# Second layernorm's normalisation moved from the vector to the scalar engine, and latent pooling of hT moved to gpsimd

A Trainium2 kernel in raw Bass, reviewed for correctness before it was run.

## The reference

~~~python
import numpy as np
import jax
import jax.numpy as jnp
def _softmax(x, axis=-1):
    return jax.nn.softmax(x, axis=axis)
def _gelu(x):
    return jax.nn.gelu(x, approximate=True)
def _silu(x):
    return jax.nn.silu(x)
def _sigmoid(x):
    return jax.nn.sigmoid(x)
def _layernorm(x, axis=-1, eps=1e-05):
    m = jnp.mean(x, axis=axis, keepdims=True)
    v = jnp.var(x, axis=axis, keepdims=True)
    return (x - m) / jnp.sqrt(v + eps)
def _scatter_add(tgt, idx, src, axis=0):
    return tgt.at[idx].add(src)
def _segment_sum(src, seg, n):
    return jax.ops.segment_sum(src, seg, n)
kernel_name = 'mk_adaln_d1_jaxref_r8_09df8c'
def setup_inputs(seed: int=0):
    np.random.seed(seed)
    _w = jnp.asarray
    def _L0_attn_setup():
        import jax, jax.numpy as jnp
        import numpy as np
        D_MODEL = 128
        N_HEADS = 16
        LATENT_HEADS = 8
        LATENT_DIM = 64
        N_LATENTS = 64
        WINDOW = 32
        HEAD_DIM = D_MODEL // N_HEADS
        LAT_HD = LATENT_DIM // LATENT_HEADS
        B, S = (2, 512)
        def _pool_to_latents(x):
            Bx, Sx, C = x.shape
            chunk = max(1, Sx // N_LATENTS)
            return x.reshape(Bx, N_LATENTS, chunk, C).mean(axis=2)
        def _local_window_attn(Q, K, V):
            Bx, H, Sx, D = Q.shape
            W = WINDOW
            nb = Sx // W
            Qb = Q.reshape(Bx, H, nb, W, D)
            Kp = jnp.pad(K, ((0, 0), (0, 0), (W, 0), (0, 0))).reshape(Bx, H, nb + 1, W, D)
            Vp = jnp.pad(V, ((0, 0), (0, 0), (W, 0), (0, 0))).reshape(Bx, H, nb + 1, W, D)
            Kw = jnp.concatenate([Kp[:, :, :-1], Kp[:, :, 1:]], axis=3)
            Vw = jnp.concatenate([Vp[:, :, :-1], Vp[:, :, 1:]], axis=3)
            i = jnp.arange(W)[:, None]
            j = jnp.arange(2 * W)[None, :]
            base = (j > i) & (j <= i + W)
            blk0 = (jnp.arange(nb) > 0)[:, None, None] | (j >= W)[None, :, :]
            mask = base[None, :, :] & blk0
            sc = jnp.einsum('bhnid,bhnjd->bhnij', Qb, Kw) / np.sqrt(D).astype(np.float32)
            sc = jnp.where(mask[None, None], sc, -jnp.inf)
            p = jax.nn.softmax(sc, axis=-1)
            out = jnp.einsum('bhnij,bhnjd->bhnid', p, Vw)
            return out.reshape(Bx, H, Sx, D)
        key = jax.random.key(seed)
        ks = jax.random.split(key, 11)
        std = 0.02
        w = lambda k, shp: jax.random.normal(k, shp, jnp.float32) * std
        return {'x': jax.random.normal(ks[0], (B, S, D_MODEL), jnp.float32), 'wq': w(ks[1], (D_MODEL, D_MODEL)), 'wk': w(ks[2], (D_MODEL, D_MODEL)), 'wv': w(ks[3], (D_MODEL, D_MODEL)), 'wgq': w(ks[4], (D_MODEL, LATENT_DIM)), 'wgk': w(ks[5], (D_MODEL, LATENT_DIM)), 'wgv': w(ks[6], (D_MODEL, LATENT_DIM)), 'r_out_w': w(ks[7], (LATENT_DIM, D_MODEL)), 'gate_local_w': w(ks[8], (N_HEADS, HEAD_DIM)), 'gate_remote_w': w(ks[9], (N_HEADS, HEAD_DIM)), 'w_out': w(ks[10], (D_MODEL, D_MODEL))}
    _L0_attn_in = _L0_attn_setup()
    def _L0_ffn_setup():
        import jax, jax.numpy as jnp
        import numpy as np
        B, S, H, F, E = (8, 256, 128, 512, 8)
        INIT_LAMBDA = 0.2
        key = jax.random.key(seed)
        ks = jax.random.split(key, 12)
        std = 0.02
        return {'hidden_states': jax.random.normal(ks[0], (B, S, H), jnp.float32), 'gate_w1': jax.random.normal(ks[1], (H, H), jnp.float32) * 0.01, 'gate_b1': jnp.zeros((H,), jnp.float32), 'gate_w2': jax.random.normal(ks[2], (E, H), jnp.float32) * 0.01, 'gate_b2': jnp.full((E,), INIT_LAMBDA, jnp.float32), 'W1': jax.random.normal(ks[3], (F, H), jnp.float32) * std, 'b1': jax.random.normal(ks[4], (F,), jnp.float32) * std, 'W2': jax.random.normal(ks[5], (H, F), jnp.float32) * std, 'b2': jax.random.normal(ks[6], (H,), jnp.float32) * std, 'TW1': jax.random.normal(ks[7], (E, F, H), jnp.float32) * std, 'Tb1': jax.random.normal(ks[8], (E, F), jnp.float32) * std, 'TW2': jax.random.normal(ks[9], (E, H, F), jnp.float32) * std, 'Tb2': jax.random.normal(ks[10], (E, H), jnp.float32) * std}
    _L0_ffn_in = _L0_ffn_setup()
    _L0_c = _w((lambda *s: np.random.randn(*s).astype(np.float32) * 0.05)(32, 128))
    _L0_wmod = _w((lambda *s: np.random.randn(*s).astype(np.float32) * 0.05)(128, 6 * 128) * 128 ** (-0.5))
    _d = {'L0_attn_x': _L0_attn_in['x'], 'L0_attn_wq': _L0_attn_in['wq'], 'L0_attn_wk': _L0_attn_in['wk'], 'L0_attn_wv': _L0_attn_in['wv'], 'L0_attn_wgq': _L0_attn_in['wgq'], 'L0_attn_wgk': _L0_attn_in['wgk'], 'L0_attn_wgv': _L0_attn_in['wgv'], 'L0_attn_r_out_w': _L0_attn_in['r_out_w'], 'L0_attn_gate_local_w': _L0_attn_in['gate_local_w'], 'L0_attn_gate_remote_w': _L0_attn_in['gate_remote_w'], 'L0_attn_w_out': _L0_attn_in['w_out'], 'L0_ffn_gate_w1': _L0_ffn_in['gate_w1'], 'L0_ffn_gate_b1': _L0_ffn_in['gate_b1'], 'L0_ffn_gate_w2': _L0_ffn_in['gate_w2'], 'L0_ffn_gate_b2': _L0_ffn_in['gate_b2'], 'L0_ffn_W1': _L0_ffn_in['W1'], 'L0_ffn_b1': _L0_ffn_in['b1'], 'L0_ffn_W2': _L0_ffn_in['W2'], 'L0_ffn_b2': _L0_ffn_in['b2'], 'L0_ffn_TW1': _L0_ffn_in['TW1'], 'L0_ffn_Tb1': _L0_ffn_in['Tb1'], 'L0_ffn_TW2': _L0_ffn_in['TW2'], 'L0_ffn_Tb2': _L0_ffn_in['Tb2'], 'L0_c': _L0_c, 'L0_wmod': _L0_wmod}
    _x0 = _d['L0_attn_x']
    _d['L0_attn_x'] = jax.random.normal(jax.random.fold_in(jax.random.key(seed), 1), (32, 256, 128), dtype=_x0.dtype)
    del _x0
    return _d
def reference(L0_attn_x, L0_attn_wq, L0_attn_wk, L0_attn_wv, L0_attn_wgq, L0_attn_wgk, L0_attn_wgv, L0_attn_r_out_w, L0_attn_gate_local_w, L0_attn_gate_remote_w, L0_attn_w_out, L0_ffn_gate_w1, L0_ffn_gate_b1, L0_ffn_gate_w2, L0_ffn_gate_b2, L0_ffn_W1, L0_ffn_b1, L0_ffn_W2, L0_ffn_b2, L0_ffn_TW1, L0_ffn_Tb1, L0_ffn_TW2, L0_ffn_Tb2, L0_c, L0_wmod):
    def _L0_attn_ref(x, wq, wk, wv, wgq, wgk, wgv, r_out_w, gate_local_w, gate_remote_w, w_out):
        import jax, jax.numpy as jnp
        import numpy as np
        D_MODEL = 128
        N_HEADS = 16
        LATENT_HEADS = 8
        LATENT_DIM = 64
        N_LATENTS = 64
        WINDOW = 32
        HEAD_DIM = D_MODEL // N_HEADS
        LAT_HD = LATENT_DIM // LATENT_HEADS
        B, S = (2, 512)
        def _pool_to_latents(x):
            Bx, Sx, C = x.shape
            chunk = max(1, Sx // N_LATENTS)
            return x.reshape(Bx, N_LATENTS, chunk, C).mean(axis=2)
        def _local_window_attn(Q, K, V):
            Bx, H, Sx, D = Q.shape
            W = WINDOW
            nb = Sx // W
            Qb = Q.reshape(Bx, H, nb, W, D)
            Kp = jnp.pad(K, ((0, 0), (0, 0), (W, 0), (0, 0))).reshape(Bx, H, nb + 1, W, D)
            Vp = jnp.pad(V, ((0, 0), (0, 0), (W, 0), (0, 0))).reshape(Bx, H, nb + 1, W, D)
            Kw = jnp.concatenate([Kp[:, :, :-1], Kp[:, :, 1:]], axis=3)
            Vw = jnp.concatenate([Vp[:, :, :-1], Vp[:, :, 1:]], axis=3)
            i = jnp.arange(W)[:, None]
            j = jnp.arange(2 * W)[None, :]
            base = (j > i) & (j <= i + W)
            blk0 = (jnp.arange(nb) > 0)[:, None, None] | (j >= W)[None, :, :]
            mask = base[None, :, :] & blk0
            sc = jnp.einsum('bhnid,bhnjd->bhnij', Qb, Kw) / np.sqrt(D).astype(np.float32)
            sc = jnp.where(mask[None, None], sc, -jnp.inf)
            p = jax.nn.softmax(sc, axis=-1)
            out = jnp.einsum('bhnij,bhnjd->bhnid', p, Vw)
            return out.reshape(Bx, H, Sx, D)
        Bx, Sx, _ = x.shape
        chunk = max(1, Sx // N_LATENTS)
        Q = (x @ wq).reshape(Bx, Sx, N_HEADS, HEAD_DIM).transpose(0, 2, 1, 3)
        K = (x @ wk).reshape(Bx, Sx, N_HEADS, HEAD_DIM).transpose(0, 2, 1, 3)
        V = (x @ wv).reshape(Bx, Sx, N_HEADS, HEAD_DIM).transpose(0, 2, 1, 3)
        local = _local_window_attn(Q, K, V)
        GQ = (x @ wgq).reshape(Bx, Sx, LATENT_HEADS, LAT_HD).transpose(0, 2, 1, 3)
        GK = _pool_to_latents(x @ wgk).reshape(Bx, N_LATENTS, LATENT_HEADS, LAT_HD).transpose(0, 2, 1, 3)
        GV = _pool_to_latents(x @ wgv).reshape(Bx, N_LATENTS, LATENT_HEADS, LAT_HD).transpose(0, 2, 1, 3)
        lsc = jnp.einsum('bhsd,bhnd->bhsn', GQ, GK) / np.sqrt(LAT_HD).astype(np.float32)
        lmask = jnp.arange(N_LATENTS)[None, :] <= (jnp.arange(Sx) // chunk)[:, None]
        lsc = jnp.where(lmask[None, None], lsc, -jnp.inf)
        lp = jax.nn.softmax(lsc, axis=-1)
        rem = jnp.einsum('bhsn,bhnd->bhsd', lp, GV)
        rem = rem.transpose(0, 2, 1, 3).reshape(Bx, Sx, LATENT_DIM) @ r_out_w
        rem = rem.reshape(Bx, Sx, N_HEADS, HEAD_DIM).transpose(0, 2, 1, 3)
        gl = jax.nn.sigmoid(jnp.einsum('bhsd,hd->bhs', Q, gate_local_w))[..., None]
        gr = jax.nn.sigmoid(jnp.einsum('bhsd,hd->bhs', Q, gate_remote_w))[..., None]
        out = gl * local + gr * rem
        out = out.transpose(0, 2, 1, 3).reshape(Bx, Sx, D_MODEL)
        return out @ w_out
    def _L0_ffn_ref(hidden_states, gate_w1, gate_b1, gate_w2, gate_b2, W1, b1, W2, b2, TW1, Tb1, TW2, Tb2):
        import jax, jax.numpy as jnp
        import numpy as np
        B, S, H, F, E = (8, 256, 128, 512, 8)
        INIT_LAMBDA = 0.2
        x = hidden_states
        h = jax.nn.relu(jnp.einsum('bsh,oh->bso', x, gate_w1) + gate_b1)
        g = jnp.einsum('bso,eo->bse', h, gate_w2) + gate_b2
        g = g.mean(axis=1)
        mW1 = W1 + jnp.einsum('be,efh->bfh', g, TW1)
        mb1 = b1 + g @ Tb1
        mW2 = W2 + jnp.einsum('be,ehf->bhf', g, TW2)
        mb2 = b2 + g @ Tb2
        u = jax.nn.gelu(jnp.einsum('bsh,bfh->bsf', x, mW1) + mb1[:, None, :])
        out = jnp.einsum('bsf,bhf->bsh', u, mW2) + mb2[:, None, :]
        return out
    x = L0_attn_x
    mod = (_silu(L0_c) @ L0_wmod).reshape(L0_c.shape[0], 6, 1, -1)
    sa, ca, ga, sb, cb, gb = (mod[:, 0], mod[:, 1], mod[:, 2], mod[:, 3], mod[:, 4], mod[:, 5])
    ga = (2 * (ga >= 0) - 1) * jnp.maximum(jnp.abs(ga), 0.25)
    gb = (2 * (gb >= 0) - 1) * jnp.maximum(jnp.abs(gb), 0.25)
    h = _layernorm(x, axis=-1) * (1 + ca) + sa
    x = x + ga * _L0_attn_ref(h, L0_attn_wq, L0_attn_wk, L0_attn_wv, L0_attn_wgq, L0_attn_wgk, L0_attn_wgv, L0_attn_r_out_w, L0_attn_gate_local_w, L0_attn_gate_remote_w, L0_attn_w_out)
    h = _layernorm(x, axis=-1) * (1 + cb) + sb
    x = x + gb * _L0_ffn_ref(h, L0_ffn_gate_w1, L0_ffn_gate_b1, L0_ffn_gate_w2, L0_ffn_gate_b2, L0_ffn_W1, L0_ffn_b1, L0_ffn_W2, L0_ffn_b2, L0_ffn_TW1, L0_ffn_Tb1, L0_ffn_TW2, L0_ffn_Tb2)
    return x
_drawn_inputs = setup_inputs
def setup_inputs(seed=0):
    import zlib
    import numpy as np
    out = dict(_drawn_inputs(seed))
    spreads = {'L0_ffn_gate_b1': (0.0, 0.8), 'L0_ffn_gate_b2': (0.20000000298023224, 0.6)}
    factors = {'L0_attn_wq': 8.0,
     'L0_attn_wk': 8.0,
     'L0_attn_wv': 8.0,
     'L0_attn_wgq': 8.0,
     'L0_attn_wgk': 8.0,
     'L0_attn_wgv': 8.0,
     'L0_attn_r_out_w': 8.0,
     'L0_attn_gate_local_w': 8.0,
     'L0_attn_gate_remote_w': 8.0,
     'L0_attn_w_out': 8.0,
     'L0_ffn_gate_w1': 8.0,
     'L0_ffn_gate_w2': 8.0,
     'L0_ffn_W1': 3.666,
     'L0_ffn_b1': 8.0,
     'L0_ffn_W2': 3.603,
     'L0_ffn_b2': 28.388,
     'L0_ffn_TW1': 6.364,
     'L0_ffn_Tb1': 8.0,
     'L0_ffn_TW2': 6.353,
     'L0_ffn_Tb2': 8.0,
     'L0_c': 2.987,
     'L0_wmod': 2.968}
    for name, (base, spread) in spreads.items():
        noise = np.random.default_rng([zlib.crc32(name.encode()), seed]).standard_normal(out[name].shape)
        drawn = base * np.exp(spread * noise) if base else spread * noise
        out[name] = jnp.asarray(drawn.astype(out[name].dtype))
    for name, factor in factors.items():
        out[name] = (out[name] * factor).astype(out[name].dtype)
    return out
~~~

## The kernel before

This version passed the check below.

Parts that the change does not touch are left out, as marked.

~~~python
from contextlib import ExitStack
import numpy as np
import concourse.bass as bass
from concourse import mybir
F32 = mybir.dt.float32
ALU = mybir.AluOpType
ACT = mybir.ActivationFunctionType
AX = mybir.AxisListType
P = 128
D = 128
H, HD = 16, 8
LH = 8
W = 32
NL = 64
E = 8
HALF = 2 * W
BIG = 1e30
def adaln_block(nc, ins, out):
    x_d = ins["L0_attn_x"]
    B, S, _ = x_d.shape
    F = ins["L0_ffn_W1"].shape[0]
    T = S // P
    NB = S // W
    BT = P // W
    POOL = S // NL
    G = H // 4
    LG = LH // 4
    J = P // E
    GB = 8
    NG = B // GB
    FC = F // P
    KW = S + W
    SCALE = float(HD) ** -0.5
    N_KBD = 16 * G
    N_VBD = 16 * 4
    with ExitStack() as ctx:
        def sb(name, shape, dt=F32):
            return ctx.enter_context(nc.sbuf_tensor(name, shape, dt))
        def sem(name):
            return ctx.enter_context(nc.semaphore(name))
        SB = [ctx.enter_context(nc.psum_tensor(f"SB{k}", [P, 512], F32)) for k in range(4)]
        WB = [ctx.enter_context(nc.psum_tensor(f"WB{k}", [P, 512], F32)) for k in range(4)]
# ... lines 43 to 53 left out
        PT = sb("PT", [P, G * 2 * S + 2 * P])
# ... lines 55 to 77 left out
        wait_carrier = sb("wait_carrier", [1, 1])
        minus_half, eps_row = sb("minus_half", [P, T]), sb("eps_row", [P, T])
        siluT = sb("siluT", [P, B])
        saT, ca1T, sbT, cb1T, gbT = (sb(n, [P, B]) for n in ("saT", "ca1T", "sbT", "cb1T", "gbT"))
        GA = sb("GA", [P, B * D])
        x_all = sb("x_all", [P, B * S])
        h2T = sb("h2T", [P, B * S])
        hsum = sb("hsum", [P, B])
        st_a, st_d = sb("st_a", [P, T, 6]), sb("st_d", [P, T, 6])
        mv_a, mv_d = sb("mv_a", [P, T, 2]), sb("mv_d", [P, T, 2])
        ve_a, ve_d = sb("ve_a", [P, T]), sb("ve_d", [P, T])
        rstd_a, rstd_d = sb("rstd_a", [P, T]), sb("rstd_d", [P, T])
        xn_a, xn_d = sb("xn_a", [P, T, D]), sb("xn_d", [P, T, D])
        hT, hpT = sb("hT", [P, S]), sb("hpT", [P, NL])
        QT = [sb(f"QT{k}", [P, S]) for k in range(2)]
        K_ch = sb("K_ch", [P, S])
        KM = sb("KM", [P, 4, S])
        bd_scale = sb("bd_scale", [P, 4])
        KBD = sb("KBD", [P, H, KW])
        mask_rows = sb("mask_rows", [P, KW])
        GQT, GKT = sb("GQT", [P, S]), sb("GKT", [NL, NL])
        GKBD = sb("GKBD", [P, LH, NL])
        V_rows = sb("V_rows", [P, T, D])
        VBD = sb("VBD", [P, NB, 4, HD * G])
        GVBD = sb("GVBD", [P, 2, LG, W])
        mx, lmx = sb("mx", [P, 4, 8]), sb("lmx", [P, T, LH])
        PlA, PlB = sb("PlA", [P, 1, LH * W]), sb("PlB", [P, 2, LH * W])
        PL = sb("PL", [P, LG, S + P])
# ... lines 106 to 116 left out
        mW2 = GA[:].rearrange("p (c b h) -> p c b h", c=FC, b=GB)
        u = [Pr[:, 2 * k:2 * k + 2, :].rearrange("p a (c s) -> p (a c) s", s=S) for k in range(2)]
        fT = [rden, a_loc]
        o_sb = [attT, y_ga]
        (mod_loaded, attn_loaded, w_loaded, tw_loaded, x_loaded, mask_ready, zeros_ready, head_ready, silu_exp,
         silu_ready, siluT_done, siluT_ready, mod_done, mod_ready, ga_ready, ga_stored, ga_loaded, wqT_done,
         wqT_ready, attn_w_ready, gate_w_done, gate_w_ready, masks_ready, wT_done, wT_ready) = (sem(n) for n in (
             "mod_loaded", "attn_loaded", "w_loaded", "tw_loaded", "x_loaded", "mask_ready", "zeros_ready",
             "head_ready", "silu_exp", "silu_ready", "siluT_done", "siluT_ready", "mod_done", "mod_ready",
             "ga_ready", "ga_stored", "ga_loaded", "wqT_done", "wqT_ready", "attn_w_ready", "gate_w_done",
             "gate_w_ready", "masks_ready", "wT_done", "wT_ready"))
        (stat_a, aggr_a, eps_a, rstd_a_s, xn_a_s, xT_done, hT_ready, hp_ready, qk_done, qt_ready, km_ready,
         k_ready, kbd_loaded, pts_ready, gqk_done, gq_ready, gkbd_ready) = (sem(n) for n in (
             "stat_a", "aggr_a", "eps_a", "rstd_a_s", "xn_a_s", "xT_done", "hT_ready", "hp_ready", "qk_done",
             "qt_ready", "km_ready", "k_ready", "kbd_loaded", "pts_ready", "gqk_done", "gq_ready", "gkbd_ready"))
        (s_ready, mx_ready, s_sub, p_ready, gv_done, gvbd_ready, v_done, vrows_ready, v_stored, vbd_loaded,
         masks_loaded, ls_ready, lmx_ready,
         ls_sub, pl_ready, gates_done, tg_ready) = (sem(n) for n in (
             "s_ready", "mx_ready", "s_sub", "p_ready", "gv_done", "gvbd_ready", "v_done", "vrows_ready", "v_stored",
             "vbd_loaded", "masks_loaded",
             "ls_ready", "lmx_ready", "ls_sub", "pl_ready", "gates_done", "tg_ready"))
        (pt_done, pt_copied, lpt_done, lpt_copied, pv_done, rden_ready, a_ready, ag_ready, lpv_done, rlden_ready,
         remn_ready, rem_done, remg_ready, att_ready, y_done, yga_ready, x1_ready) = (sem(n) for n in (
             "pt_done", "pt_copied", "lpt_done", "lpt_copied", "pv_done", "rden_ready", "a_ready", "ag_ready",
             "lpv_done", "rlden_ready", "remn_ready", "rem_done", "remg_ready", "att_ready", "y_done",
             "yga_ready", "x1_ready"))
        (stat_d, aggr_d, eps_d, rstd_d_s, xn_d_s, x2T_done, h2T_ready, hid_done, hid_summed) = (
            sem(n) for n in ("stat_d", "aggr_d", "eps_d", "rstd_d_s", "xn_d_s", "x2T_done", "h2T_ready",
                             "hid_done", "hid_summed"))
        (g_done, g_ready, mix_done, mixed, ffn1_done, gelu_done, ffn2_done, fT_ready, fin_done, o_ready) = (
            sem(n) for n in ("g_done", "g_ready", "mix_done", "mixed", "ffn1_done", "gelu_done", "ffn2_done",
                             "fT_ready", "fin_done", "o_ready"))
        stored = [sem(f"stored{k}") for k in range(2)]
        def bc(ap, shape, *axes):
            for a in axes:
                ap = ap.unsqueeze(a)
            return ap.to_broadcast(shape)
        def at_least(eng, s, value):
            if not isinstance(value, int) or value > 0:
                eng.wait_ge(s, value)
# ... lines 157 to 176 left out
        PT_BANKS = SB
        ga_dram = nc.dram_tensor("ga_rows", (B, D), F32, kind="Internal").ap()
        v_dram = nc.dram_tensor("v_rows", (S, 4, HD * G), F32, kind="Internal").ap()
# ... lines 180 to 198 left out
        N_G = N_G0 + 1 + (NG - 1) + FC + 1
        N_MOD, N_ATTN, N_W, N_TW = 16 * len(mod_w), 16 * len(attn_w), 16 * len(rest_w), 16 * 2 * E
        @block.sync
        def _(sp):
            def load_x(b):
                sp.dma_start(x_all[:, bass.ds(b * S, S)].rearrange("p (t d) -> p t d", t=T),
                             x_d[bass.ds(b, 1)].rearrange("b (t p) d -> p (b t) d", p=P)).then_inc(x_loaded, 16)
            def load(weights, loaded):
                for dst, src in weights:
                    sp.dma_start(dst[:] if not isinstance(dst, bass.AP) else dst, src).then_inc(loaded, 16)
            load_x(0)
            load(mod_w, mod_loaded)
            load(attn_w, attn_loaded)
            def step(it):
# ... lines 213 to 216 left out
                if has(it, 1):
                    sp.wait_ge(vrows_ready, it)
                    sp.dma_start(v_dram.rearrange("(t p) h n -> p t (h n)", p=P), V_rows[:]).then_inc(v_stored, 16)
                    sp.wait_ge(km_ready, it)
                    for g in range(G):
                        sp.dma_start(KBD[W * g:W * g + W, 4 * g:4 * g + 4, W:KW], KM[W * g:W * g + W]
                                     ).then_inc(kbd_loaded, 16)
                    sp.wait_ge(v_stored, 16 * it)
                    sp.wait_ge(pv_done, it)
# ... lines 226 to 243 left out
            with sp.Fori(0, NG) as g:
                for j in range(GB):
                    sp.wait_ge(o_ready, g * GB + (j + 1))
                    sp.dma_start(out[bass.ds(g * GB + j, 1)].rearrange("b (t p) d -> p (b t) d", p=P),
                                 o_sb[j % 2][:].rearrange("p (t d) -> p t d", t=T)).then_inc(stored[j % 2], 16)
            for k in range(2):
                sp.wait_ge(stored[k], 16 * B // 2)
        @block.gpsimd
        def _(pool):
            nc.gpsimd.memset(ident[:], 0.0).then_inc(mask_ready, 1)
            pool.wait_ge(mask_ready, 1)
            nc.gpsimd.affine_select(out=ident[:], in_=ident[:], compare_op=ALU.not_equal, fill=1.0, base=0,
                                    pattern=[[-1, P]], channel_multiplier=1).then_inc(mask_ready, 1)
            nc.gpsimd.memset(minus_half[:], -0.5).then_inc(mask_ready, 1)
            nc.gpsimd.memset(eps_row[:], 1e-5).then_inc(mask_ready, 1)
            nc.gpsimd.memset(r_out[:], 0.0).then_inc(zeros_ready, 1)
            nc.gpsimd.memset(tri[:], 1.0).then_inc(mask_ready, 1)
            nc.gpsimd.memset(KBD[:], 0.0).then_inc(zeros_ready, 1)
            pool.wait_ge(mask_ready, 5)
            nc.gpsimd.affine_select(out=tri[:], in_=tri[:], compare_op=ALU.is_ge, fill=0.0, base=0,
                                    pattern=[[-1, P]], channel_multiplier=1).then_inc(mask_ready, 1)
            nc.gpsimd.memset(VBD[:], 0.0).then_inc(pv_done, 1)
            def load_experts(e):
                pool.dma_start(TW1[J * e:J * e + J], ins["L0_ffn_TW1"][e].rearrange("(i j) h -> j i h", j=J)
                               ).then_inc(tw_loaded, 16)
                pool.dma_start(TW2[J * e:J * e + J], ins["L0_ffn_TW2"][e].rearrange("(i j) f -> j i f", j=J)
                               ).then_inc(tw_loaded, 16)
            def inv_std(b, aggr, mv, ve, eps, rstd, rstd_s):
                pool.wait_ge(aggr, T * (b + 1))
                nc.gpsimd.tensor_tensor(ve[:], mv[:, :, 1], eps_row[:], ALU.add).then_inc(eps, 1)
                pool.wait_ge(eps, b + 1)
                nc.gpsimd.tensor_tensor(rstd[:], ve[:], minus_half[:], ALU.pow).then_inc(rstd_s, 1)
            def step(it):
                if has(it, 1):
                    b = it - 1
                    pool.wait_ge(k_ready, b + 1)
                    nc.gpsimd.tensor_tensor(KM[:], bc(K_ch[:], [P, 4, S], 1), bc(bd_scale[:], [P, 4, S], 2), ALU.mult
                                            ).then_inc(km_ready, 1)
                if has(it, 0):
                    inv_std(it, aggr_a, mv_a, ve_a, eps_a, rstd_a, rstd_a_s)
                if has(it, 4):
                    inv_std(it - 4, aggr_d, mv_d, ve_d, eps_d, rstd_d, rstd_d_s)
                if has(it, 2):
                    b = it - 2
                    both = PT[:, 0:G * 2 * S].rearrange("p (g k s) -> p g k s", g=G, k=2)
                    for t in range(T):
                        pool.wait_ge(pt_copied, 4 * b + 2 * (t + 1))
                        tile = slice(t * P, (t + 1) * P)
                        nc.gpsimd.tensor_tensor(PT_sum[:, :, tile], both[:, :, 0, tile], both[:, :, 1, tile], ALU.add
                                                ).then_inc(pts_ready, 1)
                if has(it, 1):
                    b = it - 1
                    pool.wait_ge(gq_ready, 2 * (b + 1))
                    nc.gpsimd.tensor_tensor(GKBD[0:NL], bc(GKT[:], [NL, LH, NL], 1),
                                            bc(head[0:NL, 0:LH], [NL, LH, NL], 2), ALU.mult).then_inc(gkbd_ready, 1)
                if has(it, 3):
                    b = it - 3
                    pool.wait_ge(yga_ready, b + 1)
                    xb = x_all[:, bass.ds(b * S, S)]
                    nc.gpsimd.tensor_tensor(xb, xb, y_ga[:], ALU.add).then_inc(x1_ready, 1)
                if has(it, 2):
                    b = it - 2
                    pool.wait_ge(ag_ready, b + 1)
                    pool.wait_ge(remg_ready, b + 1)
                    at_least(pool, y_done, b)
                    nc.gpsimd.tensor_tensor(attT[:], a_gated[:], rem_g[:], ALU.add).then_inc(att_ready, 1)
            def after(it):
                if it == 0:
                    pool.wait_ge(head_ready, 1)
                if it == 1:
                    pool.wait_ge(ga_ready, 1)
                    pool.dma_start(ga_dram, ga_row).then_inc(ga_stored, 16)
                    pool.wait_ge(ga_stored, 16)
                    pool.dma_start(GA[:], bc(ga_dram.rearrange("b d -> (b d)"), [P, B * D], 0)).then_inc(ga_loaded, 16)
                if 1 <= it < 4 or it == B:
                    for e in range(2 * (it - 1), 2 * it) if it < 4 else range(6, E):
                        load_experts(e)
            pipeline(pool, step, after)
        @block.scalar
        def _(act):
            act.wait_ge(mod_loaded, N_MOD)
            nc.scalar.activation(silu_a[:], c_rows[:], ACT.Exp, scale=-1.0).then_inc(silu_exp, 1)
            act.wait_ge(siluT_done, 1)
            nc.scalar.copy(siluT[:], WB[1][:, 0:B]).then_inc(siluT_ready, 1)
# ... lines 328 to 330 left out
            def step(it):
                if has(it, 1):
                    b = it - 1
                    act.wait_ge(qk_done, b + 1)
                    at_least(act, km_ready, b)
                    nc.scalar.copy(K_ch[:], WB[0][:, S:2 * S]).then_inc(k_ready, 1)
                    for k in range(2):
                        nc.scalar.copy(QT[k][64 * k:64 * k + 64, :], WB[0][64 * k:64 * k + 64, 0:S]).then_inc(qt_ready, 1)
                if has(it, 2):
                    probs(it - 2, 1)
                if has(it, 1):
                    act.wait_ge(gqk_done, b + 1)
                    nc.scalar.activation(GQT[0:NL], WB[1][0:NL, 0:S], ACT.Copy, scale=SCALE / POOL).then_inc(gq_ready, 1)
                    nc.scalar.copy(GKT[:], WB[1][0:NL, S:S + NL]).then_inc(gq_ready, 1)
                if has(it, 2):
                    probs(it - 2, 2)
                if has(it, 1):
                    b = it - 1
                    act.wait_ge(v_done, b + 1)
                    at_least(act, vbd_loaded, N_VBD * b)
                    nc.scalar.copy(V_rows[:].rearrange("p t n -> p (t n)"), WB[3][:, 0:T * D]).then_inc(vrows_ready, 1)
                if has(it, 2):
                    probs(it - 2, 3)
                if has(it, 2):
                    b = it - 2
                    if isinstance(it, int) and it == 2:
                        act.wait_ge(ga_stored, 16)
                    act.wait_ge(lpt_done, 2 * b + 1)
                    nc.scalar.copy(PL[:, :, 0:S].rearrange("p g (t s) -> p t g s", t=T),
                                   WB[0][:].rearrange("p (t g s) -> p t g s", t=T, g=LG)).then_inc(lpt_copied, 1)
                    act.wait_ge(lpt_done, 2 * b + 2)
                    nc.scalar.copy(PL[:, :, S:S + P],
                                   WB[1][:, 0:2 * P].rearrange("p (g s) -> p g s", g=LG)).then_inc(lpt_copied, 1)
                    for q in range(4):
                        act.wait_ge(pt_done, 4 * b + (q + 1))
                        t, gp = divmod(q, 2)
                        dst = PT[:, gp * 4 * S:(gp + 1) * 4 * S].rearrange("p (k s) -> p k s", s=S)[:, :, t * P:(t + 1) * P]
                        nc.scalar.copy(dst, SB[q][:].rearrange("p (k s) -> p k s", s=P)).then_inc(pt_copied, 1)
                if has(it, 4):
                    b = it - 4
                    act.wait_ge(x2T_done, b + 1)
                    nc.scalar.activation(h2T[:, bass.ds(b * S, S)], SB[0][:, 0:S], ACT.Identity,
                                         scale=cb1T[:, bass.ds(b, 1)], bias=sbT[:, bass.ds(b, 1)]).then_inc(h2T_ready, 1)
                    act.wait_ge(hid_done, b + 1)
                    nc.scalar.activation(SB[1][:, 0:S], SB[1][:, 0:S], ACT.Relu, bias=gate_b1[:],
                                         accum_out=hsum[:, bass.ds(b, 1)]).then_inc(hid_summed, 1)
                if has(it, 0):
                    act.wait_ge(xT_done, it + 1)
                    at_least(act, hp_ready, it)
                    if isinstance(it, int) and it == 0:
                        act.wait_ge(mod_ready, 4)
                    nc.scalar.activation(hT[:], SB[0][:, 0:S], ACT.Identity, scale=ca1T[:, bass.ds(it, 1)],
                                         bias=saT[:, bass.ds(it, 1)]).then_inc(hT_ready, 1)
                if has(it, 1):
                    b = it - 1
# ... lines 386 to 421 left out
        def _(dve):
# ... lines 423 to 432 left out
            then(nc.vector.reciprocal(silu_c[:], silu_b[:]))
            nc.vector.tensor_tensor(silu_b[:], silu_c[:], c_rows[:], ALU.mult).then_inc(silu_ready, 1)
            dve.wait_ge(mask_ready, 2)
            beside(nc.vector.tensor_reduce(quad[:], ident[:].rearrange("p (h c) -> p h c", h=4), AX.X, ALU.add))
            then(nc.vector.tensor_reduce(head[:], ident[:].rearrange("p (h d) -> p h d", d=HD), AX.X, ALU.add))
# ... lines 438 to 440 left out
            def modulation():
                dve.wait_ge(mod_done, 1)
                for dst, k, add in ((saT, 0, 0.0), (ca1T, 1, 1.0), (sbT, 2, 0.0), (cb1T, 3, 1.0)):
                    nc.vector.tensor_scalar(dst[:], WB[0][:, k * B:(k + 1) * B], add, None, ALU.add).then_inc(mod_ready, 1)
            def stats(src, st, stat, mv, aggr, b):
                for t in range(T):
# ... lines 447 to 449 left out
                for t in range(T):
                    nc.vector.bn_aggr(mv[:, t, :], st[:, t, :]).then_inc(aggr, 1)
            def normed(src, mv, rstd, xn, xn_s):
                for t in range(T):
                    nc.vector.tensor_scalar(xn[:, t, :], src[:, t * D:(t + 1) * D], mv[:, t, 0:1], rstd[:, t:t + 1],
                                            ALU.subtract, ALU.mult).then_inc(xn_s, 1)
            def maximum(b, k):
                dve.wait_ge(s_ready, 4 * b + (k + 1))
# ... lines 458 to 466 left out
            def latent_maximum(b, t, m):
                dve.wait_ge(ls_ready, 2 * b + (t + 1))
                nc.vector.tensor_reduce(lmx[:, t, :], WB[1 - t][:, 0:LH * m].rearrange("p (h j) -> p h j", h=LH),
                                        AX.X, ALU.max).then_inc(lmx_ready, 1)
            def latent_lowered(b, t, pl, m):
                dve.wait_ge(lmx_ready, 2 * b + (t + 1))
                at_least(dve, lpt_done, 2 * b)
                nc.vector.tensor_tensor(pl[:].rearrange("p k (h n) -> p h k n", n=W),
                                        WB[1 - t][:, 0:LH * m].rearrange("p (h k n) -> p h k n", h=LH, n=W),
                                        bc(lmx[:, t, :], [P, LH, m // W, W], 2, 2), ALU.subtract).then_inc(ls_sub, 1)
            def output_times_ga(b):
                dve.wait_ge(y_done, b + 1)
                if isinstance(b, int) and b == 0:
                    dve.wait_ge(ga_loaded, 16)
                at_least(dve, x1_ready, b)
                nc.vector.tensor_tensor(y_ga[:].rearrange("p (t d) -> p t d", t=T),
                                        WB[3][:, 0:S].rearrange("p (t d) -> p t d", t=T),
                                        bc(GA[:, bass.ds(b * D, D)], [P, T, D], 1), ALU.mult).then_inc(yga_ready, 1)
            def step(it):
                tail = isinstance(it, int) and it >= B + 2
                if tail and has(it, 3):
                    output_times_ga(it - 3)
                if has(it, 0):
                    dve.wait_ge(x_loaded, 16 * (it + 1))
                    stats(x_all[:, bass.ds(it * S, S)], st_a, stat_a, mv_a, aggr_a, it)
                if has(it, 4):
                    dve.wait_ge(x1_ready, it - 4 + 1)
                    stats(x_all[:, bass.ds((it - 4) * S, S)], st_d, stat_d, mv_d, aggr_d, it - 4)
                if has(it, 0):
                    dve.wait_ge(rstd_a_s, it + 1)
                    at_least(dve, xT_done, it)
                    normed(x_all[:, bass.ds(it * S, S)], mv_a, rstd_a, xn_a, xn_a_s)
                    if isinstance(it, int) and it == 0:
                        modulation()
                if has(it, 4):
                    b = it - 4
                    dve.wait_ge(rstd_d_s, b + 1)
                    at_least(dve, x2T_done, b)
                    normed(x_all[:, bass.ds(b * S, S)], mv_d, rstd_d, xn_d, xn_d_s)
                if has(it, 2):
                    b = it - 2
                    dve.wait_ge(lpv_done, b + 1)
                    nc.vector.reciprocal(rlden[:], WB[0][:, P:2 * P]).then_inc(rlden_ready, 1)
                    dve.wait_ge(rlden_ready, b + 1)
                    at_least(dve, rem_done, b)
                    nc.vector.tensor_tensor(rem_n[:], WB[0][:, 0:P], rlden[:], ALU.mult).then_inc(remn_ready, 1)
                if has(it, 1):
                    b = it - 1
                    dve.wait_ge(gv_done, b + 1)
                    at_least(dve, lpv_done, b)
                    nc.vector.tensor_tensor(GVBD[:].rearrange("p k g (h d) -> p (k g) h d", h=4),
                                            bc(WB[1][:, 0:2 * LG * HD].rearrange("p (n d) -> p n d", d=HD), [P, 2 * LG, 4, HD], 2),
                                            bc(pool_bd[:].rearrange("p (h d) -> p h d", h=4), [P, 2 * LG, 4, HD], 1),
                                            ALU.mult).then_inc(gvbd_ready, 1)
                if has(it, 3) and not tail:
                    output_times_ga(it - 3)
                if has(it, 2):
                    b = it - 2
                    dve.wait_ge(pv_done, b + 2)
                    nc.vector.reciprocal(rden[:], SB[2][:, S:2 * S]).then_inc(rden_ready, 1)
                    dve.wait_ge(rden_ready, b + 1)
                    nc.vector.tensor_tensor(a_loc[:], SB[2][:, 0:S], rden[:], ALU.mult).then_inc(a_ready, 1)
                if has(it, 0):
                    dve.wait_ge(hT_ready, it + 1)
                    nc.vector.tensor_reduce(hpT[:], hT[:].rearrange("p (n k) -> p n k", k=POOL), AX.X, ALU.add
                                            ).then_inc(hp_ready, 1)
                if has(it, 2):
                    b = it - 2
                    dve.wait_ge(a_ready, b + 1)
                    dve.wait_ge(tg_ready, b + 1)
                    at_least(dve, att_ready, b)
                    nc.vector.scalar_tensor_tensor(a_gated[:], tg[:, 0, :], 1.0, a_loc[:], ALU.add, ALU.mult).then_inc(ag_ready, 1)
                    dve.wait_ge(rem_done, b + 1)
                    nc.vector.scalar_tensor_tensor(rem_g[:], tg[:, 1, :], 1.0, WB[3][:, 0:S], ALU.add, ALU.mult
                                                   ).then_inc(remg_ready, 1)
                if has(it, 1):
                    b = it - 1
                    for t, pl, m in latent_tiles:
# ... lines 545 to 552 left out
            def mixed_rows(g, m):
# ... lines 554 to 558 left out
                else:
                    c, half = divmod(m - 8, 2)
                    dst = mW2[:, c, :, half * 64:half * 64 + 64].rearrange("p b r -> p r b")
                    base = W2T[:, c, half * 64:half * 64 + 64]
                nc.vector.tensor_tensor(dst, psum, bc(base, [P, 64, GB], 2), ALU.add).then_inc(mixed, 1)
            def experts(g0, g1, done):
                cols = slice(g0 * GB, g1 * GB)
                n_b = (g1 - g0) * GB
                dve.wait_ge(g_done, done + 1)
                nc.vector.tensor_scalar(gT[:, cols], WB[2][0:E, 0:n_b] if g0 == 0 else SB[0][0:E, 0:n_b], 1.0 / S,
                                        gate_b2[:], ALU.mult, ALU.add).then_inc(g_ready, 1)
                dve.wait_ge(g_done, done + 2)
                rows, biases = (WB[2], SB[3]) if g0 == 0 else (SB[1], SB[2])
                for g in range(g0, g1):
                    nc.vector.tensor_tensor(Gd[:, g * J * GB:(g + 1) * J * GB].rearrange("p (j b) -> p j b", j=J),
                                            bc(rows[:, (g - g0) * GB:(g - g0 + 1) * GB], [P, J, GB], 1),
                                            bc(jmask[:], [P, J, GB], 2), ALU.mult).then_inc(g_ready, 1)
                dve.wait_ge(g_done, done + 3)
                for c in range(FC):
                    nc.vector.tensor_scalar(mb1T[:, c, cols], biases[:, c * n_b:(c + 1) * n_b], b1_col[:, c:c + 1], None,
                                            ALU.add).then_inc(g_ready, 1)
                then(nc.vector.tensor_scalar(mb2T[:, cols], biases[:, FC * n_b:(FC + 1) * n_b], b2_col[:], None, ALU.add))
                nc.vector.tensor_tensor(gmb2T[:, cols], mb2T[:, cols], gbT[:, cols], ALU.mult).then_inc(g_ready, 1)
            def after(it):
                if it == B + 1:
# ... lines 584 to 588 left out
                if it == 0:
                    dve.wait_ge(attn_loaded, N_ATTN)
                    beside(nc.vector.tensor_copy(wv[:].rearrange("p (h d g) -> p g h d", h=4, d=HD),
                                               wv_in[:].rearrange("p (g h d) -> p g h d", g=G, h=4)))
                    then(nc.vector.tensor_tensor(gate_cols[:, 0:2 * H].rearrange("p (k h) -> p k h", k=2), bc(head[:], [P, 2, H], 1),
                                                 bc(gate_col[:], [P, 2, H], 2), ALU.mult))
                    nc.vector.tensor_scalar(w_out_half[:], w_out[:], 0.5, None, ALU.mult).then_inc(attn_w_ready, 1)
                    for g, sign, size, dst in ((WB[2][0:B, 0:D], ga_sign, ga_abs, ga_row), (WB[2][:, P:P + B], gb_sign, gb_abs, gbT)):
                        then(nc.vector.tensor_scalar(sign[:], g, 0.0, 2.0, ALU.is_ge, ALU.mult))
                        then(nc.vector.scalar_tensor_tensor(size[:], sign[:], -1.0, g, ALU.add, ALU.mult))
                        then(nc.vector.tensor_scalar(size[:], size[:], 0.25, None, ALU.max))
                        then(nc.vector.scalar_tensor_tensor(dst[:], sign[:], -1.0, size[:], ALU.add, ALU.mult))
                    nc.vector.memset(wait_carrier[:], 0.0).then_inc(ga_ready, 1)
                    dve.wait_ge(mask_ready, 6)
                    then(nc.vector.tensor_copy(ones_bd[:].rearrange("p (h d) -> p h d", h=4), bc(quad[:], [P, 4, HD], 2)))
                    then(nc.vector.tensor_scalar(pool_bd[:], ones_bd[:], 1.0 / POOL, None, ALU.mult))
                    then(nc.vector.tensor_tensor(tri4[:].rearrange("p (k c) -> p k c", k=4), tri[:].rearrange("p (k c) -> p k c", k=4),
                                                 bc(quad[:], [P, 4, W], 2), ALU.mult))
                    then(nc.vector.tensor_reduce(cur[:], tri4[:].rearrange("p (k c) -> p c k", k=4), AX.X, ALU.add))
                    beside(nc.vector.tensor_scalar(win[:, 0:W], cur[:], -BIG, None, ALU.mult))
                    then(nc.vector.tensor_scalar(win[:, W:HALF], cur[:], 1.0, BIG, ALU.subtract, ALU.mult))
                    for q in range(4):
                        rows = slice(W * q, W * q + W)
                        first = 0 if q % 2 == 0 else W
                        beside(nc.vector.tensor_copy(mask_rows[rows, first:first + S].rearrange("p (k j) -> p k j", j=HALF),
                                                   bc(win[rows, :], [W, S // HALF, HALF], 1)))
# ... lines 615 to 619 left out
                    for k, half in ((0, slice(64, P)), (1, slice(0, 64))):
                        beside(nc.vector.tensor_copy(QT[k][half, :].rearrange("p (n j) -> p n j", j=64), bc(ident[half, half], [64, S // 64, 64], 1)))
                    beside(nc.vector.tensor_copy(GQT[NL:P, :].rearrange("p (n k) -> p n k", k=POOL), bc(ident[NL:P, NL:P], [NL, NL, POOL], 2)))
                    beside(nc.vector.tensor_scalar(GKBD[NL:P], bc(tri[NL:P, NL:P], [NL, LH, NL], 1), 1.0, BIG, ALU.subtract, ALU.mult))
                    beside(nc.vector.tensor_copy(e_rows[:], bc(ident[0:E, 0:E], [E, E, J], 2)))
                    then(nc.vector.tensor_reduce(jmask[:], ident[:].rearrange("p (e j) -> p j e", j=J), AX.X, ALU.add))
                    nc.vector.memset(wait_carrier[:], 0.0).then_inc(masks_ready, 1)
            pipeline(dve, step, after)
            def out_row(g, j):
# ... lines 629 to 631 left out
                nc.vector.tensor_tensor(o_sb[j % 2][:], SB[2 + j % 2][:, 0:S], x_all[:, bass.ds((g * GB + j) * S, S)],
                                        ALU.add).then_inc(o_ready, 1)
            def group(g, last):
                for m in range(8, 16):
                    mixed_rows(g, m)
                for j in range(GB):
# ... lines 638 to 640 left out
                    nc.vector.tensor_scalar(fT[j % 2][:], SB[j % 2][:, 0:S], gbT[:, bass.ds(g * GB + j, 1)],
                                            gmb2T[:, bass.ds(g * GB + j, 1)], ALU.mult, ALU.add).then_inc(fT_ready, 1)
                    if not last and j >= GB - 2:
                        for m in range(4 * (j - GB + 2), 4 * (j - GB + 3)):
# ... lines 645 to 655 left out
        def _(pe):
            mm = nc.tensor.matmul
            pe.wait_ge(mask_ready, 2)
            pe.wait_ge(silu_ready, 1)
            nc.tensor.transpose(WB[1][:, 0:B], silu_b[:], ident[0:B, 0:B]).then_inc(siluT_done, 1)
# ... lines 661 to 702 left out
            def projections(it):
                b = it - 1
                pe.wait_ge(hT_ready, b + 1)
                bank_free(pe, it, (2, ls_sub, 2, 2))
                mm(WB[0][:, S:2 * S], wk[:], hT[:], start=True, stop=True)
                mm(WB[0][:, 0:S], wq[:], hT[:], start=True, stop=True).then_inc(qk_done, 1)
                pe.wait_ge(hp_ready, b + 1)
                bank_free(pe, it, (2, ls_sub, 2, 1))
                mm(WB[1][0:NL, 0:S], wgq[:], hT[:], start=True, stop=True)
                mm(WB[1][0:NL, S:S + NL], wgk[:], hpT[:], start=True, stop=True).then_inc(gqk_done, 1)
                bank_free(pe, it, (3, remg_ready, 1, 1), (2, vrows_ready, 1, 1))
                if isinstance(it, int) and it == 1:
# ... lines 715 to 727 left out
            def scores(it):
                b = it - 1
                pe.wait_ge(qt_ready, 2 * (b + 1))
                pe.wait_ge(kbd_loaded, N_KBD * (b + 1))
                if isinstance(it, int) and it == 1:
                    pe.wait_ge(masks_loaded, 16 * 4)
# ... lines 734 to 766 left out
            def values(it):
# ... lines 768 to 770 left out
                for kb in range(NB):
                    for g in range(G):
# ... lines 773 to 778 left out
                        mm(dst, VBD[:, kb].rearrange("p h (d g) -> p g (h d)", g=G)[:, g, :], pt, start=(kb == 0),
                           stop=(kb == NB - 1), skip_group_check=True)
                pe.wait_ge(pts_ready, T * (b + 1))
                for g in range(G):
                    last = mm(SB[2][W * g:W * g + W, S:2 * S], ones_bd[:], PT_sum[:, g, :], start=False, stop=True,
# ... lines 784 to 806 left out
            def latent_scores(it):
                b = it - 1
                pe.wait_ge(gq_ready, 2 * (b + 1))
                pe.wait_ge(gkbd_ready, b + 1)
                for t, m in ((0, W), (1, NL)):
                    if t == 0:
# ... lines 813 to 817 left out
            def step(it):
# ... lines 819 to 834 left out
                if has(it, 4):
                    pe.wait_ge(xn_d_s, T * (it - 4 + 1))
                    bank_free(pe, it, (2, pt_copied, 4, 1), (5, h2T_ready, 1, 1))
                    for t in range(T):
                        last = nc.tensor.transpose(SB[0][:, t * P:(t + 1) * P], xn_d[:, t, :], ident[:])
                    last.then_inc(x2T_done, 1)
                if has(it, 2):
                    values(it)
# ... lines 843 to 945 left out
_NAMES = ["L0_attn_x", "L0_attn_wq", "L0_attn_wk", "L0_attn_wv", "L0_attn_wgq", "L0_attn_wgk", "L0_attn_wgv",
# ... lines 947 to 949 left out
def kernel(**inputs):
# ... lines 951 to 954 left out
    for name in _NAMES:
        a = np.ascontiguousarray(inputs[name])
        arrays[f"in_{name}"] = a
        ins[name] = nc.dram_tensor(f"in_{name}", a.shape, mybir.dt.from_np(a.dtype), kind="ExternalInput").ap()
    x = arrays["in_L0_attn_x"]
    out = nc.dram_tensor("out_x", x.shape, mybir.dt.from_np(x.dtype), kind="ExternalOutput").ap()
# ... lines 961 to 964 left out
~~~

## The change

The change takes work off the vector engine inside the block pipeline. The second layernorm becomes one scalar-engine affine per row tile, `rstd_d * x + shift_d`, with gpsimd preparing `shift_d = -mean * rstd`. The four-token pooling that fills `hpT` becomes two pairwise gpsimd adds through `hp2`. New semaphores carry the hand-offs, and the `mask_ready` thresholds rise by one for the new `minus_one` constant.

~~~diff
--- before.py
+++ after.py
@@ -86,10 +86,11 @@
         st_a, st_d = sb("st_a", [P, T, 6]), sb("st_d", [P, T, 6])
         mv_a, mv_d = sb("mv_a", [P, T, 2]), sb("mv_d", [P, T, 2])
         ve_a, ve_d = sb("ve_a", [P, T]), sb("ve_d", [P, T])
         rstd_a, rstd_d = sb("rstd_a", [P, T]), sb("rstd_d", [P, T])
+        minus_one, neg_d, shift_d = sb("minus_one", [P, T]), sb("neg_d", [P, T]), sb("shift_d", [P, T])
         xn_a, xn_d = sb("xn_a", [P, T, D]), sb("xn_d", [P, T, D])
-        hT, hpT = sb("hT", [P, S]), sb("hpT", [P, NL])
+        hT, hp2, hpT = sb("hT", [P, S]), sb("hp2", [P, S // 2]), sb("hpT", [P, NL])
         QT = [sb(f"QT{k}", [P, S]) for k in range(2)]
         K_ch = sb("K_ch", [P, S])
         KM = sb("KM", [P, 4, S])
         bd_scale = sb("bd_scale", [P, 4])
@@ -125,11 +126,11 @@
              "head_ready", "silu_exp", "silu_ready", "siluT_done", "siluT_ready", "mod_done", "mod_ready",
              "ga_ready", "ga_stored", "ga_loaded", "wqT_done", "wqT_ready", "attn_w_ready", "gate_w_done",
              "gate_w_ready", "masks_ready", "wT_done", "wT_ready"))
         (stat_a, aggr_a, eps_a, rstd_a_s, xn_a_s, xT_done, hT_ready, hp_ready, qk_done, qt_ready, km_ready,
-         k_ready, kbd_loaded, pts_ready, gqk_done, gq_ready, gkbd_ready) = (sem(n) for n in (
+         k_ready, neg_d_s, shift_d_s, hp2_s, kbd_loaded, pts_ready, gqk_done, gq_ready, gkbd_ready) = (sem(n) for n in (
              "stat_a", "aggr_a", "eps_a", "rstd_a_s", "xn_a_s", "xT_done", "hT_ready", "hp_ready", "qk_done",
-             "qt_ready", "km_ready", "k_ready", "kbd_loaded", "pts_ready", "gqk_done", "gq_ready", "gkbd_ready"))
+             "qt_ready", "km_ready", "k_ready", "neg_d_s", "shift_d_s", "hp2_s", "kbd_loaded", "pts_ready", "gqk_done", "gq_ready", "gkbd_ready"))
         (s_ready, mx_ready, s_sub, p_ready, gv_done, gvbd_ready, v_done, vrows_ready, v_stored, vbd_loaded,
          masks_loaded, ls_ready, lmx_ready,
          ls_sub, pl_ready, gates_done, tg_ready) = (sem(n) for n in (
              "s_ready", "mx_ready", "s_sub", "p_ready", "gv_done", "gvbd_ready", "v_done", "vrows_ready", "v_stored",
@@ -255,12 +256,13 @@
             nc.gpsimd.affine_select(out=ident[:], in_=ident[:], compare_op=ALU.not_equal, fill=1.0, base=0,
                                     pattern=[[-1, P]], channel_multiplier=1).then_inc(mask_ready, 1)
             nc.gpsimd.memset(minus_half[:], -0.5).then_inc(mask_ready, 1)
             nc.gpsimd.memset(eps_row[:], 1e-5).then_inc(mask_ready, 1)
+            nc.gpsimd.memset(minus_one[:], -1.0).then_inc(mask_ready, 1)
             nc.gpsimd.memset(r_out[:], 0.0).then_inc(zeros_ready, 1)
             nc.gpsimd.memset(tri[:], 1.0).then_inc(mask_ready, 1)
             nc.gpsimd.memset(KBD[:], 0.0).then_inc(zeros_ready, 1)
-            pool.wait_ge(mask_ready, 5)
+            pool.wait_ge(mask_ready, 6)
             nc.gpsimd.affine_select(out=tri[:], in_=tri[:], compare_op=ALU.is_ge, fill=0.0, base=0,
                                     pattern=[[-1, P]], channel_multiplier=1).then_inc(mask_ready, 1)
             nc.gpsimd.memset(VBD[:], 0.0).then_inc(pv_done, 1)
             def load_experts(e):
@@ -282,8 +284,12 @@
                 if has(it, 0):
                     inv_std(it, aggr_a, mv_a, ve_a, eps_a, rstd_a, rstd_a_s)
                 if has(it, 4):
                     inv_std(it - 4, aggr_d, mv_d, ve_d, eps_d, rstd_d, rstd_d_s)
+                    nc.gpsimd.tensor_tensor(neg_d[:], mv_d[:, :, 0], minus_one[:], ALU.mult).then_inc(neg_d_s, 1)
+                    pool.wait_ge(rstd_d_s, it - 4 + 1)
+                    pool.wait_ge(neg_d_s, it - 4 + 1)
+                    nc.gpsimd.tensor_tensor(shift_d[:], neg_d[:], rstd_d[:], ALU.mult).then_inc(shift_d_s, 1)
                 if has(it, 2):
                     b = it - 2
                     both = PT[:, 0:G * 2 * S].rearrange("p (g k s) -> p g k s", g=G, k=2)
                     for t in range(T):
@@ -306,8 +312,15 @@
                     pool.wait_ge(ag_ready, b + 1)
                     pool.wait_ge(remg_ready, b + 1)
                     at_least(pool, y_done, b)
                     nc.gpsimd.tensor_tensor(attT[:], a_gated[:], rem_g[:], ALU.add).then_inc(att_ready, 1)
+                if has(it, 0):
+                    pool.wait_ge(hT_ready, it + 1)
+                    nc.gpsimd.tensor_tensor(hp2[:], hT[:].rearrange("p (m k) -> p m k", k=2)[:, :, 0],
+                                            hT[:].rearrange("p (m k) -> p m k", k=2)[:, :, 1], ALU.add).then_inc(hp2_s, 1)
+                    pool.wait_ge(hp2_s, it + 1)
+                    nc.gpsimd.tensor_tensor(hpT[:], hp2[:].rearrange("p (n k) -> p n k", k=2)[:, :, 0],
+                                            hp2[:].rearrange("p (n k) -> p n k", k=2)[:, :, 1], ALU.add).then_inc(hp_ready, 1)
             def after(it):
                 if it == 0:
                     pool.wait_ge(head_ready, 1)
                 if it == 1:
@@ -350,8 +363,15 @@
                     at_least(act, vbd_loaded, N_VBD * b)
                     nc.scalar.copy(V_rows[:].rearrange("p t n -> p (t n)"), WB[3][:, 0:T * D]).then_inc(vrows_ready, 1)
                 if has(it, 2):
                     probs(it - 2, 3)
+                if has(it, 4):
+                    b = it - 4
+                    act.wait_ge(shift_d_s, b + 1)
+                    at_least(act, x2T_done, b)
+                    for t in range(T):
+                        nc.scalar.activation(xn_d[:, t, :], x_all[:, bass.ds(b * S + t * D, D)], ACT.Identity,
+                                             scale=rstd_d[:, t:t + 1], bias=shift_d[:, t:t + 1]).then_inc(xn_d_s, 1)
                 if has(it, 2):
                     b = it - 2
                     if isinstance(it, int) and it == 2:
                         act.wait_ge(ga_stored, 16)
@@ -497,13 +517,8 @@
                     at_least(dve, xT_done, it)
                     normed(x_all[:, bass.ds(it * S, S)], mv_a, rstd_a, xn_a, xn_a_s)
                     if isinstance(it, int) and it == 0:
                         modulation()
-                if has(it, 4):
-                    b = it - 4
-                    dve.wait_ge(rstd_d_s, b + 1)
-                    at_least(dve, x2T_done, b)
-                    normed(x_all[:, bass.ds(b * S, S)], mv_d, rstd_d, xn_d, xn_d_s)
                 if has(it, 2):
                     b = it - 2
                     dve.wait_ge(lpv_done, b + 1)
                     nc.vector.reciprocal(rlden[:], WB[0][:, P:2 * P]).then_inc(rlden_ready, 1)
@@ -525,12 +540,8 @@
                     dve.wait_ge(pv_done, b + 2)
                     nc.vector.reciprocal(rden[:], SB[2][:, S:2 * S]).then_inc(rden_ready, 1)
                     dve.wait_ge(rden_ready, b + 1)
                     nc.vector.tensor_tensor(a_loc[:], SB[2][:, 0:S], rden[:], ALU.mult).then_inc(a_ready, 1)
-                if has(it, 0):
-                    dve.wait_ge(hT_ready, it + 1)
-                    nc.vector.tensor_reduce(hpT[:], hT[:].rearrange("p (n k) -> p n k", k=POOL), AX.X, ALU.add
-                                            ).then_inc(hp_ready, 1)
                 if has(it, 2):
                     b = it - 2
                     dve.wait_ge(a_ready, b + 1)
                     dve.wait_ge(tg_ready, b + 1)
@@ -598,9 +609,9 @@
                         then(nc.vector.scalar_tensor_tensor(size[:], sign[:], -1.0, g, ALU.add, ALU.mult))
                         then(nc.vector.tensor_scalar(size[:], size[:], 0.25, None, ALU.max))
                         then(nc.vector.scalar_tensor_tensor(dst[:], sign[:], -1.0, size[:], ALU.add, ALU.mult))
                     nc.vector.memset(wait_carrier[:], 0.0).then_inc(ga_ready, 1)
-                    dve.wait_ge(mask_ready, 6)
+                    dve.wait_ge(mask_ready, 7)
                     then(nc.vector.tensor_copy(ones_bd[:].rearrange("p (h d) -> p h d", h=4), bc(quad[:], [P, 4, HD], 2)))
                     then(nc.vector.tensor_scalar(pool_bd[:], ones_bd[:], 1.0 / POOL, None, ALU.mult))
                     then(nc.vector.tensor_tensor(tri4[:].rearrange("p (k c) -> p k c", k=4), tri[:].rearrange("p (k c) -> p k c", k=4),
                                                  bc(quad[:], [P, 4, W], 2), ALU.mult))
~~~

## The check

The check is the build for the chip, then a run in the instruction-level simulator with its race detector on. The run must end, and the outputs must be finite and agree with the reference within bounds. The ways it can end:

A. it passes
B. a data race: two accesses to the same memory (SBUF, PSUM or DRAM) that nothing orders, a PSUM bank conflict among them
C. a semaphore race: a wait that different increments can meet, or an increment or clear that is not ordered with a wait and can change what the wait sees
D. deadlock or hang: instructions wait on each other for ever, whether the build finds the cycle, the simulator stops, or the run times out
E. NaN or inf turns up in an output or on the way
F. wrong values: finite, but they differ from the reference by more than the check allows
G. a read of memory that was never written or still holds another tile's data, or an access out of bounds
H. the build refuses the kernel: no space, an operand or instruction that the hardware rules do not allow, or a check of the builder such as low-precision accumulation
I. the chip stops the program with an error

## The review, before the run

Sizes: B=32, S=256, T=2, POOL=4. Steps run from 0 to 35, and stage 4 handles block `it - 4`.

**`rstd_d` and `shift_d` reuse (least trusted).** Gpsimd writes both and the scalar engine now reads both. The read-after-write is sound: `act.wait_ge(shift_d_s, b + 1)` follows the `rstd_d` write in gpsimd order. The open question is what keeps gpsimd's next write behind the scalar engine's read.

- Before, the vector engine was the reader. Its `normed` for block b preceded its `bn_aggr` for b+1, so `pool.wait_ge(aggr, T * (b + 1))` covered the reuse. With the reader moved, that wait does not by itself cover the scalar engine's read.
- No wait on `xn_d_s` was added to gpsimd, so the order must come from elsewhere.
- Through step 33 gpsimd waits on `pt_copied`. The scalar engine raises it after `xn_d` in the same step. `k_ready` at the top of steps up to 32 also helps. Hence every `rstd_d` write through step 34 is ordered.
- At step 34 the scalar engine reads `rstd_d` and `shift_d` for block 30. Stage 2 has ended, so gpsimd has no `pt_copied` wait there. It does only stage 4 and `x1` for block 31.
- `x1` waits on `yga_ready`. The tail form of `output_times_ga(31)` runs before `stats` of block 30 on the vector engine, so it cannot follow `xn_d` of block 30.
- At step 35 gpsimd waits for `aggr_d >= 64`. The vector engine reaches it after `x1_ready >= 32`, with no visible wait on the scalar engine or on the transposes of block 30. Gpsimd then overwrites `rstd_d` and `shift_d`.
- Only a hidden vector-engine wait that proves the scalar engine's read of block 30 complete could close this. It would have to sit in the body of `after` past step 34 or inside `stats`. The visible guard there is `it == B + 1`, which is too early.

By time the read probably finishes first, but nothing shown orders it. The Trainium skill's architecture overview says the engines run in parallel and synchronise only through semaphores.

**`mv_d`.** The vector engine lost its wait on `rstd_d_s`. Its `bn_aggr` for b+1 still follows `x1_ready >= b + 2`, which gpsimd raises after `neg_d` of b. Safe.

**`ve_d`, `neg_d`.** The new gpsimd waits on `rstd_d_s` and `neg_d_s` cover the reads after writes of `rstd_d` and `neg_d`, and `pool.wait_ge(eps, b + 1)` covers that of `ve_d`. Later overwrites are on the same engine and also behind `aggr_d`. Safe.

**`xn_d`.** The scalar engine waits `x2T_done >= b`, PE waits `T * (b + 1)`, and there are T increments per block. Safe.

**`hT`, `hp2`, `hpT`.** Gpsimd waits `hT_ready`, and the next `hT` write waits `hp_ready`. The same chain covers `hp2` reuse. The `hpT` overwrite inherits the old `hT_ready` protection against PE's projection read. Safe.

**Orders lost with the old vector-engine `hp_ready`.** For steps from 2 on, projections into WB[0] and WB[1] wait on `ls_sub`, which comes later in vector order than the old pooling. WB[3] waits on `vrows_ready` at step 2 and on `remg_ready` from step 3 on. At step 1, `mod_ready` reaches PE through `hT_ready`. These look closed.

**Deadlock.** Gpsimd's `hT_ready` wait is last in its step, after KM, shift, `GKBD`, `x1` and `attT`, so `hT` needs nothing behind it. The scalar engine's wait on `shift_d_s` goes back to `stats`, which needs only `x1_ready` from the prior step. No cycle.

**Counts.** `mask_ready`: ident 1 and 2, `minus_half` 3, `eps_row` 4, `minus_one` 5, `tri` 6, select 7. Waits of 6 and 7 match.

**Shapes, scope and numerics.** The pair views give [P,128] and then [P,64], summing four tokens as before. Every later block in the scalar step that uses `b` sets its own. The fp32 affine equals the old subtract-and-multiply up to rounding. The additions are three semaphores and about half a KiB per partition.

Chances: A 0.34, B 0.52, C 0.02, D 0.04, E 0.01, F 0.02, G 0.01, H 0.03, I 0.01.

Forecast: B

## The result

The version failed with a data race.

~~~text
RaceCondition: Single-core race (core 0)
WRITE(rstd_d) without proper synchronization with prior op READ(rstd_d) which is Activation instruction #770, but this WRITE is only synchronized with Activation instructions through #768.
Prior Instruction I-801 : ACT Activation wait:S[x2T_done]>=30 out=[dt.float32@xn_d_set:[[256, 128], [1, 128]]] in=[dt.float32@x_all_set+7680:[[8192, 128], [1, 128]], dt.float32@shift_d_set:[[2, 128], [1, 1]], dt.float32@rstd_d_set:[[2, 128], [1, 1]], 0] func=ActivationFunctionType.Identity  update:S[xn_d_s]++1
Current Instruction I-472 :  PL TensorTensor wait:S[eps_d]>=32 out=[dt.float32@rstd_d_set:[[2, 128], [1, 2]]] in=[dt.float32@ve_d_set:[[2, 128], [1, 2]], dt.float32@minus_half_set:[[2, 128], [1, 2]]] op=AluOpType.pow  update:S[rstd_d_s]++1
~~~

## The repair

A later version passed the same check. Against the failing version:

~~~diff
--- before.py
+++ after.py
@@ -278,18 +278,19 @@
             def step(it):
                 if has(it, 1):
                     b = it - 1
                     pool.wait_ge(k_ready, b + 1)
                     nc.gpsimd.tensor_tensor(KM[:], bc(K_ch[:], [P, 4, S], 1), bc(bd_scale[:], [P, 4, S], 2), ALU.mult
                                             ).then_inc(km_ready, 1)
                 if has(it, 0):
                     inv_std(it, aggr_a, mv_a, ve_a, eps_a, rstd_a, rstd_a_s)
                 if has(it, 4):
+                    at_least(pool, xn_d_s, T * (it - 4))
                     inv_std(it - 4, aggr_d, mv_d, ve_d, eps_d, rstd_d, rstd_d_s)
                     nc.gpsimd.tensor_tensor(neg_d[:], mv_d[:, :, 0], minus_one[:], ALU.mult).then_inc(neg_d_s, 1)
                     pool.wait_ge(rstd_d_s, it - 4 + 1)
                     pool.wait_ge(neg_d_s, it - 4 + 1)
                     nc.gpsimd.tensor_tensor(shift_d[:], neg_d[:], rstd_d[:], ALU.mult).then_inc(shift_d_s, 1)
                 if has(it, 2):
                     b = it - 2
                     both = PT[:, 0:G * 2 * S].rearrange("p (g k s) -> p g k s", g=G, k=2)
                     for t in range(T):
~~~

## Why

**The fault.** The change moved the reader of `rstd_d` to another engine and added no guard for the next overwrite that holds on every trip. Gpsimd still writes `rstd_d`, through `nc.gpsimd.tensor_tensor(rstd[:], ve[:], minus_half[:], ALU.pow).then_inc(rstd_s, 1)`. The reader is now the scalar engine: `scale=rstd_d[:, t:t + 1], bias=shift_d[:, t:t + 1]).then_inc(xn_d_s, 1)`. The wait `act.wait_ge(shift_d_s, b + 1)` orders the write of block b before its read. Of the added lines, `pool.wait_ge(hT_ready, it + 1)` orders that read before the write of block b+1 while stage 0 runs, up to step 31, and none does after that.

**Why the old code held.** The reader used to be `normed` on the vector engine. It ran before that engine's `bn_aggr` of the next block. Gpsimd's `pool.wait_ge(aggr, T * (b + 1))` therefore covered the reuse as a side effect. With the reader on the scalar engine, that wait does not by itself cover it.

**The trip in the message.** The prior read waits `x2T_done>=30`, and the wait is `at_least(act, x2T_done, b)`, so b is 30. Its input offset 7680 is 30 * 256, so t is 0. The stage uses `it - 4`, so the read belongs to step 34. The current write waits `eps_d>=32`, from `pool.wait_ge(eps, b + 1)`, so b is 31 and the step is 35.

**Why the earlier trips were ordered.** While stage 2 runs, up to step 33, gpsimd waits `pool.wait_ge(pt_copied, 4 * b + 2 * (t + 1))` after its layernorm work. At step 33, b is 31 and the last target is 128. The scalar engine raises `pt_copied` after its `xn_d` work of that step. This orders the reads of block 29 before the write of block 30 at step 34.

**What is missing at the tail.** At step 34 gpsimd has only the layernorm work of block 30 (`inv_std`, `neg_d`, `shift_d`) and the `x1` add of block 31. That add waits `yga_ready`. The vector engine runs `output_times_ga(31)` before `stats` of block 30, so `yga_ready` precedes the read. At step 35 `aggr_d` reaches 64 through `x1_ready`, again without waiting for the scalar engine's read of block 30. This agrees with the message, which finds the write ordered only through #768 when the read is #770. Which instruction #768 is cannot be counted from the printed lines.

**The repair.** Its single added line is `at_least(pool, xn_d_s, T * (it - 4))`. For block 31 the target is 2 * 31 = 62. The scalar engine raises `xn_d_s` twice per block, so 62 means that both tiles of blocks 0 to 30 are finished. The wait stands before `inv_std`, so it covers `rstd_d` and the later write of `shift_d`. It is a real cure: the increment sits on the reading instruction itself. The later version passed the same check.

`shift_d` had the same gap, since it is read by the same activation and rewritten at step 35. The tool stopped at `rstd_d`, so a report for `shift_d` was not run. The pooling through `hp2`, the `minus_one` constant and the raised `mask_ready` thresholds are unchanged in the passing version and play no part in the fault.

**Not settled.** The message shows that no order existed. It calls the read the prior operation, and it does not show that any value was wrong.

## On a chip

It could do harm: if gpsimd overtook the scalar engine at the tail, block 30 would be normalised with the scale or shift of block 31 and give wrong values without an error. The architecture page of the Trainium skill says that the engines are independent processors and that unsynchronised access to the same memory is a real hazard. How likely the overtaking is on a chip is not shown.

## The review in hindsight

The review was right in letter, buffer and trip. The deciding step was to ask what holds back gpsimd's next write, then to follow the incidental guards until they end: "At step 34 the scalar engine reads `rstd_d` and `shift_d` for block 30. Stage 2 has ended, so gpsimd has no `pt_copied` wait there." The message points to that read and to the write of block 31 in the next step, as the review went on to say.

One sentence gives no reason: "By time the read probably finishes first". No printed line gives the timing; the message does call the read the prior operation, and the missing order does not depend on it.

The review also left open that `stats` or the body of `after` might hold a closing wait. The report shows that nothing there ordered the pair.

## What to carry to other kernels

When a read moves to another engine, look for the wait that held back the next write to that buffer. It may have been a side effect of the old reader's program order, and its cover can disappear with the move.
In a software pipeline, check that order again in the drain steps, where the stages whose semaphores happened to link two engines have already stopped. Check whether a wait on the reader's own completion semaphore, counted per block, stands before the overwrite on every trip.
